# A change to a kernel

A Trainium2 kernel in raw Bass. Each change is traced through the code before it is run; then its result is given, and at the end why.

## The inputs

The reference program's inputs, by name, type and shape:

~~~text
x: float32 [3125, 64]
src: int32 [103125]
dst: int32 [103125]
edge_attr_16: float32 [103125, 16]
edge_attr_8: float32 [103125, 8]
edge_weight: float32 [103125]
L0_gnn_W_rad1: float32 [8, 64]
L0_gnn_b_rad1: float32 [64]
L0_gnn_W_rad2: float32 [64, 64]
L0_gnn_b_rad2: float32 [64]
L0_gnn_W_sph1: float32 [16, 64]
L0_gnn_b_sph1: float32 [64]
L0_gnn_W_sph2: float32 [64, 64]
L0_gnn_b_sph2: float32 [64]
L0_gnn_Wq: float32 [64, 64]
L0_gnn_Wk: float32 [64, 64]
L0_gnn_Wv: float32 [64, 64]
L1_gnn_W1: float32 [64, 128]
L1_gnn_as1: float32 [2, 64]
L1_gnn_ad1: float32 [2, 64]
L1_gnn_b1: float32 [128]
L1_gnn_W2: float32 [128, 128]
L1_gnn_as2: float32 [2, 64]
L1_gnn_ad2: float32 [2, 64]
L1_gnn_b2: float32 [64]
~~~

## The kernel

This version passes the check below. Parts that the changes do not touch are left out, as marked.

~~~python
import concourse.bass as bass
from concourse import mybir
from concourse.alu_op_type import AluOpType as ALU
from contextlib import ExitStack
P = 128
N, D, E = 3125, 64, 103125
NT = -(-N // P)
TAIL = N - (NT - 1) * P
NCH = -(-E // P)
G = 4
STEPS = 4
BODY = G * STEPS
NI = -(-(NCH + NT - 1) // BODY) * BODY
NB = NI // BODY
KB = -(-NI // P)
NIP = KB * P
NG = NI // G
RING = NI // 13
RG = RING // G
HALF = RING // 2
F8, F16 = 8, 16
F = F8 + F16
EP = NIP * P
DST_PAD = 4095
HEADS, HD = 8, 8
NX = 5
H, C = 2, 64
AVG = 32.0
EPS = 1e-5
BIG = 2.0 ** 100
BANK = 512
TG = 5
PL = 65
NS = NT + 3
def gnn(nc, x, src_rows, dst_rows, ew_rows, attrs, w_rad1, b_rad1, w_rad2, b_rad2, w_sph1, b_sph1, w_sph2, b_sph2,
        wq, wk, wv, g1_w, g1_as, g1_ad, g1_b, g2_w, g2_as, g2_ad, g2_b, out):
    f32, bf16, i32 = mybir.dt.float32, mybir.dt.bfloat16, mybir.dt.int32
    ACT = mybir.ActivationFunctionType
    AX = mybir.AxisListType
    ET = mybir.EngineType
    ds = bass.ds
    ctx = ExitStack()
    with ctx:
        def sb(name, shape, dt=f32):
            return ctx.enter_context(nc.sbuf_tensor(name, shape, dt))
        def sem(name):
            return ctx.enter_context(nc.semaphore(name))
        table = nc.dram_tensor("table", [NT * P, P], f32, kind="Internal").ap()
        ds_dram = nc.dram_tensor("ds_dram", [NIP // 8, 2, 8 * P], bf16, kind="Internal").ap()
        iota_f = sb("iota_f", [P, P])
        iota_p = sb("iota_p", [P, 1])
        iota_t = sb("iota_t", [P, NT])
        tile_no = sb("tile_no", [P, NT - 1])
        item_no = sb("item_no", [P, KB])
        ident = sb("ident", [P, P])
        ones = sb("ones", [P, P])
        ones_bf = sb("ones_bf", [PL, P], bf16)
        iota_b = sb("iota_b", [P, P], bf16)
        zeros_bf = sb("zeros_bf", [1, BANK], bf16)
        w_in = sb("w_in", [F, P])
        b_in = sb("b_in", [P, 1])
        w_out = sb("w_out", [P, D])
        b_out2 = sb("b_out2", [PL, 2, D])
        b_part = sb("b_part", [PL, 3, D])
        b_out = sb("b_out", [PL, G, D], bf16)
        w_qkv = sb("w_qkv", [D, 3 * D])
        w1x = sb("w1x", [D, H * C + 4])
        w2x = sb("w2x", [P, H * C + 4])
        att = sb("att", [P, 4, H * C])
        att_prod = sb("att_prod", [P, H * C])
        b1_b = sb("b1_b", [P, H * C])
        b2_b = sb("b2_b", [P, C])
        x1 = sb("x1", [P, NT * D])
        h_in = sb("h_in", [P, NT * H * C])
        stat = sb("stat", [P, 4, NT])
        node_m = sb("node_m", [P, 6, NT * H])
        part3 = h_in[:, 0:3 * NT * D // 2].bitcast(bf16).rearrange("p (s n) -> p s n", s=3)
        asd = sb("asd", [P, NT, 4])
# ... lines 79 to 97 left out
        dl_e = sb("dl_e", [P, NIP])
        hi_e = sb("hi_e", [P, NIP])
        ew_e = sb("ew_e", [P, NIP])
        keep_f = sb("keep_f", [P, KB, P], bf16)
        keep_b = sb("keep_b", [P, KB, P], bf16)
        not_first = sb("not_first", [P, KB, P], bf16)
        not_last = sb("not_last", [P, KB, P], bf16)
        ends = sb("ends", [1, 2, NIP])
        links = sb("links", [1, 4, NIP], bf16)
        runs = sb("runs", [1, 2, NIP])
        carry_c = sb("carry_c", [P, 2 * KB])
        edge_x = sb("edge_x", [P, (H + NX) * NIP])
        l_r = edge_x[:, 0:H * NIP].rearrange("p (h n) -> p h n", h=H)
        ex = edge_x[:, H * NIP:(H + NX) * NIP].rearrange("p (q n) -> p q n", q=NX)
        p_e, l_e, ind_e = ex[:, 0:H, :], ex[:, H:2 * H, :], ex[:, 2 * H, :]
        t_a = edge_x[:, 2 * H * NIP:2 * H * NIP + NT * D]
        kv_rows = edge_x[:, 0:NT * P].rearrange("p (t f) -> p t f", f=P)
        ring = sb("ring", [P, RING, P])
        attrs_t = sb("attrs_t", [F, 2, G * P])
        hid_s = sb("hid_s", [P, 2, G * P])
        bc_d = sb("bc_d", [P, 2, 8 * P], bf16)
        bc_s = sb("bc_s", [P, 2, 8 * P], bf16)
        oh_n = sb("oh_n", [P, 4, G * P], bf16)
        work = sb("work", [P, 2 * STEPS, G * P])
        oh_e, msg = work[:, 0:STEPS, :], work[:, STEPS:2 * STEPS, :]
        oh_b = work[:, 0:STEPS // 2, :].rearrange("p a n -> p (a n)").bitcast(bf16).rearrange("p (j n) -> p j n", j=STEPS)
        msg3 = work[:, STEPS // 2:2 * STEPS, :].rearrange("p a n -> p (a n)").rearrange("p (j s n) -> p j s n", j=STEPS, s=3)
        top_half = lambda t: t.bitcast(bf16)[:, 1::2]
        bc_ds = work[:].rearrange("p a n -> p (a n)").bitcast(bf16).rearrange("p (b n) -> p b n", b=4)
        blk = lambda n: work[:, 2 * n:2 * n + 2, :].rearrange("p a n -> p (a n)")[:, 0:KB * P].rearrange("p (k e) -> p k e", e=P)
        src_r, dst_ri, ew_r, tmp_i = blk(0).bitcast(i32), blk(1).bitcast(i32), blk(2), blk(3).bitcast(i32)
        bf_r = [bc_s[:, n, 0:KB * P] for n in range(2)]
        dst_r = sb("dst_r", [P, KB, P])
        oh_hi = sb("oh_hi", [P, 2, 8 * NS], bf16)
        t12 = sb("t12", [P, 2 * G * D])
        t1, t2 = t12[:, 0:G * D], t12[:, G * D:2 * G * D]
        sel = [t12[:, 0:8 * H * NS], stage[:, 0:8 * H * NS]]
# ... lines 135 to 139 left out
        ps = ctx.enter_context(nc.psum_tensor("ps", [P, 8 * BANK], f32))
        HID = 4 * BANK
        WQ = 6 * BANK
        SUMS = 6 * BANK + NT * H * C - 6 * BANK
        assert SUMS + NT * NX <= 7 * BANK
        consts_made = sem("consts_made")
        consts_f = sem("consts_f")
# ... lines 147 to 163 left out
        achain = sem("achain")
# ... lines 165 to 178 left out
        ring_free = sem("ring_free")
        at_ready = [sem(f"at_ready{i}") for i in range(2)]
        at_free = sem("at_free")
        bd_ready = [sem(f"bd_ready{i}") for i in range(2)]
        bd_free = sem("bd_free")
# ... lines 184 to 186 left out
        chain_s = sem("chain_s")
        hid_mm = sem("hid_mm")
        hs_ready = sem("hs_ready")
        hs_free = sem("hs_free")
        ohn_ready = sem("ohn_ready")
# ... lines 192 to 211 left out
        sd_ready = sem("sd_ready")
        out_ready = sem("out_ready")
        out_done = sem("out_done")
        def load_regs(engine, row, at, n, top):
            _, v = nc.values_load_multi_w_load_instructions(
                row[0:1, ds(at, n)], engines=[engine], min_val=0, max_val=top,
                skip_runtime_bounds_check_because="worked out as a count of at most that many")
            return v
        block = ctx.enter_context(nc.Block())
        @block.sync
        def _(sp):
            sp.dma_start(last_i[:], dst_rows.rearrange("(k p) e -> p k e", p=P)[:, :, P - 1],
                         allow_slow_non_contiguous=True).then_inc(last_in, 16)
            sp.dma_start(x1[:, 0:(NT - 1) * D].rearrange("p (t d) -> p t d", d=D),
                         x[0:(NT - 1) * P, :].rearrange("(t p) d -> p t d", p=P)).then_inc(x_in, 16)
            sp.wait_ge(consts_f, 1)
            sp.dma_start(x1[0:TAIL, (NT - 1) * D:NT * D], x[(NT - 1) * P:N, :]).then_inc(x_in, 16)
            n = 0
            for dst, s in ((w_in[0:F8, 0:D], w_rad1), (w_in[F8:F, D:2 * D], w_sph1),
                           (b_in[0:D, :], b_rad1.rearrange("(d a) -> d a", a=1)),
                           (b_in[D:P, :], b_sph1.rearrange("(d a) -> d a", a=1)),
                           (w_out[0:D, :], w_rad2), (w_out[D:P, :], w_sph2),
                           *((b_out2[32 * s:32 * s + 1, i, :], b.rearrange("(a d) -> a d", a=1))
                             for s in range(3) for i, b in enumerate((b_rad2, b_sph2))),
                           (w_qkv[:, 0:D], wq), (w_qkv[:, D:2 * D], wk), (w_qkv[:, 2 * D:3 * D], wv),
                           (w1x[:, 0:H * C], g1_w), (w2x[:, 0:H * C], g2_w),
                           (att[:, 0, :], g1_as.rearrange("h c -> (h c)").partition_broadcast(P)),
                           (att[:, 1, :], g1_ad.rearrange("h c -> (h c)").partition_broadcast(P)),
                           (att[:, 2, :], g2_as.rearrange("h c -> (h c)").partition_broadcast(P)),
                           (att[:, 3, :], g2_ad.rearrange("h c -> (h c)").partition_broadcast(P)),
                           (b1_b[:], g1_b.partition_broadcast(P)), (b2_b[:], g2_b.partition_broadcast(P))):
                sp.dma_start(dst, s).then_inc(weights_in, 16)
                n += 1
            assert n == N_WEIGHTS
            sp.wait_ge(bfrow_ready, 1)
            sp.sem_inc(bfrow_ready, -1)
            for k in range(KB):
                for s in range(2):
                    sp.dma_start(ds_dram[k * P // 8:(k + 1) * P // 8, s, :].rearrange("a (b e) -> a b e", e=P),
                                 bf_r[s][:, k * P:(k + 1) * P]).then_inc(bfrow_out, 16)
            def write_table(row_out):
                with sp.Fori(0, NT // TG) as i:
                    sp.wait_ge(rows_ready, 1)
                    sp.sem_inc(rows_ready, -1)
                    sp.dma_start(table.rearrange("(t p) f -> p t f", p=P)[:, ds(i * TG, TG), :],
                                 row_out[:, ds(i * TG, TG), :]).then_inc(rows_written, 16)
            write_table(kv_rows)
            sp.wait_ge(bfrow_out, 16 * 2 * KB)
            sp.wait_ge(items_ready, 1)
            sp.sem_inc(items_ready, -1)
            with sp.Fori(0, NB) as it:
                for hb in range(2):
                    sp.wait_ge(bd_free, 1)
                    sp.sem_inc(bd_free, -1)
                    sp.dma_start(bc_d[:, hb, :], ds_dram[ds(it * 2 + hb, 1), 0, :].rearrange("a e -> (a e)")
                                 .partition_broadcast(P)).then_inc(bd_ready[hb], 16)
                    cs = load_regs(ET.SP, c_row, it * BODY + hb * 8, 8, NIP - 1)
                    for gb in range(2):
                        sp.wait_ge(at_free, 1)
                        sp.sem_inc(at_free, -1)
                        for j in range(G):
                            sp.dma_start(attrs_t[:, gb, j * P:(j + 1) * P], attrs[:, ds(cs[gb * G + j] * P, P)]
                                         ).then_inc(at_ready[gb], 16)
            for layer in range(2):
                write_table(h_rows)
                with sp.Fori(0, NI // 32) as it:
                    for b in range(4):
                        sp.wait_ge(bc_free, 1)
                        sp.sem_inc(bc_free, -1)
                        sp.dma_start(bc_ds[:, b, :], ds_dram[ds(it * 4 + b, 1), :, :].rearrange("a s e -> (a s e)")
                                     .partition_broadcast(P)).then_inc(bc_ready[b], 16)
            sp.wait_ge(out_ready, 1)
            sp.sem_inc(out_ready, -1)
            sp.dma_start(out[0:(NT - 1) * P, :].rearrange("(t p) d -> p t d", p=P),
                         t_a[:, 0:(NT - 1) * D].rearrange("p (t d) -> p t d", d=D)).then_inc(out_done, 16)
            sp.dma_start(out[(NT - 1) * P:N, :], t_a[0:TAIL, (NT - 1) * D:NT * D]).then_inc(out_done, 16)
            sp.wait_ge(out_done, 32)
        @block.gpsimd
        def _(pool):
            g = nc.gpsimd
            g.iota(iota_f[:], [[1, P]], base=0, channel_multiplier=0, allow_small_or_imprecise_dtypes=True)
            g.iota(iota_p[:], [[1, 1]], base=0, channel_multiplier=1, allow_small_or_imprecise_dtypes=True)
            g.iota(iota_t[:], [[1, NT]], base=0, channel_multiplier=0, allow_small_or_imprecise_dtypes=True)
            g.iota(tile_no[:], [[1, NT - 1]], base=1, channel_multiplier=0, allow_small_or_imprecise_dtypes=True)
            g.iota(item_no[:], [[P, KB]], base=0, channel_multiplier=1,
                   allow_small_or_imprecise_dtypes=True).then_inc(consts_made, 1)
            pool.wait_ge(cidx_ready, 1)
            pool.sem_inc(cidx_ready, -1)
            for k in range(KB):
                for dst, rows in ((dst_ri, dst_rows), (src_r, src_rows), (ew_r, ew_rows)):
                    g.indirect_dma_start(dst[:, k, :], None, rows, bass.IndirectOffsetOnAxis(c_idx[:, k:k + 1], 0)
                                         ).then_inc(rows_gathered, 16)
            pool.sem_inc(ring_free, RG)
            pool.wait_ge(rows_t, 1)
            def pass_on(layer, turn, q):
                turns = layer * (NI // RING) + turn
                pool.wait_ge(g_sem[q % 4], turns * (16 * G * RG // 4) + 16 * G * (q // 4 + 1))
                pool.sem_inc(gathered, 1)
            with pool.Fori(0, 3) as layer:
                pool.wait_ge(rows_written, 16 * (NT // TG))
                pool.sem_inc(rows_written, -(16 * (NT // TG)))
                with pool.Fori(0, NI // RING) as turn:
                    for q in range(RG):
                        if q % (RG // 2) == 0:
                            s0 = q * G
                            g.tensor_copy(idx[:, s0:s0 + HALF], src_e[:, ds(turn * RING + s0, HALF)]
                                          ).then_inc(idx_staged, 1)
                            pool.wait_ge(idx_staged, 1)
# ... lines 320 to 332 left out
        def _(act):
            a = nc.scalar
            def evacuate(width, row_out, first, n_side, side):
                with act.Fori(0, NT // TG) as i:
                    act.wait_ge(stage_mm, 1)
                    act.sem_inc(stage_mm, -1)
                    a.copy(xT[0:width, :], ps[0:width, 0:TG * P]).then_inc(xT_ready, 1)
                    act.wait_ge(proj_mm, 1)
                    act.sem_inc(proj_mm, -1)
                    pr = ps[:, 2 * BANK:2 * BANK + TG * 256].rearrange("p (t f) -> p t f", f=256)
                    a.copy(row_out[:, ds(i * TG, TG), :], pr[:, :, first:first + P]).then_inc(rows_ready, 1)
                    o = 0 if first else P
                    a.copy(side[:, ds(i * TG * n_side, TG * n_side)].rearrange("p (t f) -> p t f", f=n_side),
                           pr[:, :, o:o + n_side]).then_inc(proj_free, 1)
                act.drain().then_inc(proj_done, 1)
            def sqrt_var():
                act.wait_ge(var_ready, 1)
                act.sem_inc(var_ready, -1)
                a.activation(stat[:, 2, :], stat[:, 1, :], ACT.Sqrt).then_inc(sd_ready, 1)
            evacuate(D, kv_rows, D, D, t_a)
            def silu(gb):
                act.wait_ge(hid_mm, 1)
                act.sem_inc(hid_mm, -1)
                act.sem_inc(at_free, 1)
                act.wait_ge(hs_free, 1)
                act.sem_inc(hs_free, -1)
                a.activation(hid_s[:, gb, :], ps[:, HID + gb * BANK:HID + (gb + 1) * BANK], ACT.Silu,
                             bias=b_in[:, 0:1]).then_inc(hs_ready, 1)
            act.wait_ge(weights_in, 16 * N_WEIGHTS)
            act.sem_inc(at_free, 2)
            with act.Fori(0, NG // 2) as it:
                silu(0)
                silu(1)
            sqrt_var()
            for layer in range(2):
                evacuate(D if layer == 0 else P, h_rows, 0, 4, asd[:, :, :].rearrange("p t f -> p (t f)"))
                for h in range(H):
                    act.wait_ge(shift_ready, 1)
                    act.sem_inc(shift_ready, -1)
                    a.activation(l_r[:, h, :], l_r[:, h, :], ACT.Exp).then_inc(exp_ready, 1)
                act.wait_ge(shift_ready, 1)
                act.sem_inc(shift_ready, -1)
                a.activation(node_m[:, 4:6, :], node_m[:, 2:4, :], ACT.Exp).then_inc(exp_nodes, 1)
            sqrt_var()
        @block.vector
        def _(dve):
            v = nc.vector
            def link(ins, n=1):
                ins.then_inc(chain, 1)
                dve.wait_ge(chain, 1)
                dve.sem_inc(chain, -1)
            v.memset(x1[:, (NT - 1) * D:NT * D], 0.0)
            v.memset(w_in[:], 0.0)
            v.memset(b_out[:], 0.0)
            v.memset(b_out2[:], 0.0)
# ... lines 388 to 417 left out
            v.tensor_copy(t_row[:], ps[0:1, 0:NIP])
            v.tensor_copy(c_row[:], ps[0:1, 2 * BANK:2 * BANK + NIP]).then_inc(tr_done, 1)
            dve.wait_ge(weights_in, 16 * N_WEIGHTS)
            link(v.tensor_tensor(b_part[:, 0, :], b_out2[:, 0, :], b_out2[:, 1, :], ALU.add))
            for s in range(2):
# ... lines 423 to 431 left out
            def stage_tiles(inp, width):
                with dve.Fori(0, NT // TG) as i:
                    dve.wait_ge(in_ready, 1)
                    dve.sem_inc(in_ready, -1)
                    v.tensor_copy(stage[:, 0:TG * width], inp[:, ds(i * TG * width, TG * width)]
                                  ).then_inc(stage_ready, 1)
            dve.wait_ge(x_in, 32)
# ... lines 439 to 441 left out
            dve.sem_inc(proj_done, -1)
            def split3(srcv, dst3, r0, r1):
                link(v.tensor_copy(dst3[0], srcv))
                link(v.tensor_tensor(r0, srcv, dst3[0], ALU.subtract))
                link(v.tensor_copy(dst3[1], r0))
                link(v.tensor_tensor(r1, r0, dst3[1], ALU.subtract))
                return v.tensor_copy(dst3[2], r1)
            hf = NT * D // 2
# ... lines 450 to 459 left out
            v.tensor_copy(bf_r[1], tmp_i[:].rearrange("p k e -> p (k e)")).then_inc(bfrow_ready, 1)
            def to_edges(dst):
                dve.sem_inc(tr_ready, 1)
                dve.wait_ge(tr_mm, 1)
                dve.sem_inc(tr_mm, -1)
                return v.tensor_copy(dst, ps[:, 2 * BANK:2 * BANK + NIP])
            link(to_edges(dl_e[:]))
            link(v.tensor_copy(tmp_r[:], src_r[:]))
# ... lines 468 to 472 left out
            link(to_edges(ew_e[:]))
            def mask(dst, a_, b_):
                link(v.tensor_tensor(dst, a_, b_, ALU.not_equal))
                link(v.tensor_scalar(dst, dst, -BIG, None, ALU.mult))
            mask(keep_f[:, :, 1:P], dst_r[:, :, 1:P], dst_r[:, :, 0:P - 1])
            mask(keep_b[:, :, 0:P - 1], dst_r[:, :, 1:P], dst_r[:, :, 0:P - 1])
# ... lines 479 to 482 left out
            link(last)
            def to_rows(dst, a_, b_):
                v.tensor_copy(carry_c[:, 0:KB], a_)
                v.tensor_copy(carry_c[:, KB:2 * KB], b_).then_inc(ends_ready, 1)
                dve.wait_ge(ends_mm, 1)
                dve.sem_inc(ends_mm, -1)
                v.tensor_copy(dst[:, 0, :], ps[0:1, 0:NIP])
                return v.tensor_copy(dst[:, 1, :], ps[0:1, 2 * BANK:2 * BANK + NIP])
            link(to_rows(ends, dst_r[:, :, 0], dst_r[:, :, P - 1]))
            carry = ends
            e0, e1 = ends[:, 0, :], ends[:, 1, :]
            R = NIP
            link(v.tensor_tensor(runs[:, 1, 0:R - 1], t_row[:, 1:R], t_row[:, 0:R - 1], ALU.not_equal))
            def link_mask(dst, a_, b_):
                link(v.tensor_tensor(runs[:, 0, 0:R - 1], a_, b_, ALU.not_equal))
                link(v.tensor_tensor(runs[:, 0, 0:R - 1], runs[:, 0, 0:R - 1], runs[:, 1, 0:R - 1], ALU.max))
                link(v.tensor_scalar(dst, runs[:, 0, 0:R - 1], -BIG, None, ALU.mult))
            link_mask(links[:, 0, 1:R], e1[:, 0:R - 1], e1[:, 1:R])
            link_mask(links[:, 1, 0:R - 1], e0[:, 1:R], e0[:, 0:R - 1])
# ... lines 502 to 510 left out
            dve.sem_inc(parts_ready, 1)
            def one_hot_nodes(o, hb, half):
                return v.tensor_scalar(oh_n[:, o, :], bc_d[:, hb, half * G * P:(half + 1) * G * P], iota_p[:, 0:1],
                                       None, ALU.is_equal)
            def step0(gi, slot, j, make=None, finish=True, chain_on=True):
                b = WQ + (j % 2) * BANK
                jn, jp = (j + 1) % STEPS, (j - 1) % STEPS
                g3 = lambda t: t.rearrange("p (g d) -> p g d", d=D)
                rows = ring[:, ds(slot * G, G), :] if chain_on else None
                rest = lambda q: v.tensor_tensor(msg3[:, jp, q + 1, :], msg3[:, jp, q, :],
                                                 top_half(msg3[:, jp, q, :]), ALU.subtract)
# ... lines 522 to 552 left out
                if chain_on:
                    dve.wait_ge(chain, 1)
                    dve.sem_inc(chain, -1)
                    v.tensor_tensor(alw[:].rearrange("p (g h) -> p g h", h=HEADS),
                                    al[:].rearrange("p (g h) -> p g h", h=HEADS),
                                    ew_e[:, ds(gi * G, G)].unsqueeze(2).to_broadcast([P, G, HEADS]), ALU.mult
                                    ).then_inc(chain, 1)
                if make is not None:
                    for i in range(G):
                        v.tensor_scalar(oh_b[:, jn, i * P:(i + 1) * P], iota_b[:],
                                        dl_e[:, ds(make * BODY + jn * G + i, 1)], None, ALU.is_equal)
                if chain_on:
                    dve.wait_ge(chain, 1)
# ... lines 566 to 572 left out
            RB = RG // STEPS
# ... lines 574 to 588 left out
            step0(None, None, 0, chain_on=False)
            def layer_norm(dst, srcv):
                s3 = lambda t: t.rearrange("p (t d) -> p t d", d=D)
                bc = lambda t: t.unsqueeze(2).to_broadcast([P, NT, D])
# ... lines 593 to 607 left out
            for layer in range(2):
# ... lines 609 to 615 left out
                link(split3(a_src, [as3[:, s, :, :] for s in range(3)],
                            r0[:, 0:n].rearrange("p (h t) -> p h t", h=H), r1[:, 0:n].rearrange("p (h t) -> p h t", h=H)))
                split3(asd[:, :, H:2 * H], [ad3[:].rearrange("p (t h s) -> p s t h", h=H, s=3)[:, s] for s in range(3)],
                       r0[:, 0:n].rearrange("p (t h) -> p t h", h=H), r1[:, 0:n].rearrange("p (t h) -> p t h", h=H)
                       ).then_inc(parts_ready, 1)
                dve.sem_inc(sel_free, 2)
                def make1(b, hb):
                    dve.wait_ge(bc_ready[b], 16)
                    dve.sem_inc(bc_ready[b], -16)
                    v.tensor_scalar(oh_n8(hb), bc_ds[:, b, 0:8 * P], iota_p[:, 0:1], None, ALU.is_equal)
                    v.tensor_scalar(bc_s[:, hb, :], bc_ds[:, b, 8 * P:16 * P], iota_p[:, 0:1], None, ALU.is_equal
                                    ).then_inc(sel_oh, 1)
                def tile_hot(c8, hb):
                    v.tensor_tensor(hi8(hb)[:, :, 0:NT],
                                    hi_e[:, ds(c8 * 8, 8)].unsqueeze(2).to_broadcast([P, 8, NT]),
                                    iota_t[:].unsqueeze(1).to_broadcast([P, 8, NT]), ALU.is_equal).then_inc(hi_made, 1)
                def pick(hb):
                    o = WQ + hb * BANK
                    dve.wait_ge(hi_made, 1)
                    dve.sem_inc(hi_made, -1)
                    dve.wait_ge(sel_mm, 1)
                    dve.sem_inc(sel_mm, -1)
                    v.tensor_tensor(sel[hb].rearrange("p (g h t) -> p g h t", g=8, h=H),
                                    ps[:, o:o + 8 * H * NS].rearrange("p (g h t) -> p g h t", g=8, h=H),
                                    hi8(hb).unsqueeze(2).to_broadcast([P, 8, H, NS]), ALU.mult).then_inc(chain, 1)
                def logits(c8, hb):
                    dve.wait_ge(chain, 1)
                    dve.sem_inc(chain, -1)
                    dve.sem_inc(sel_free, 1)
                    v.tensor_reduce(l_e[:, :, ds(c8 * 8, 8)], sel[hb].rearrange("p (g h t) -> p h g t", g=8, h=H),
                                    AX.X, ALU.add)
                def step1(c8, b):
                    pick(b % 2)
                    make1(b, b % 2)
                    logits(c8, b % 2)
                    tile_hot(c8 + 2, b % 2)
                dve.sem_inc(bc_free, 4)
                for hb in range(2):
                    make1(hb, hb)
                    tile_hot(hb, hb)
                for b in range(2, 4):
                    step1(b - 2, b)
                with dve.Fori(1, NI // 32) as it:
                    for b in range(4):
                        step1(it * 4 + b - 2, b)
                for hb in range(2):
                    pick(hb)
                    logits(NI // 8 - 2 + hb, hb)
                dve.wait_ge(bc_free, 4)
                dve.sem_inc(bc_free, -4)
                link(v.memset(l_e[:, :, NI:NIP], 0.0))
                v.scalar_tensor_tensor(l_e[:], l_e[:], 0.2, l_e[:], ALU.mult, ALU.max).then_inc(lrow_ready, 1)
                for h in range(H):
                    dve.wait_ge(lrow_mm, 1)
                    dve.sem_inc(lrow_mm, -1)
                    link(v.tensor_copy(l_r[:, h, :], ps[:, 2 * h * BANK:2 * h * BANK + NIP]))
                for h in range(H):
                    lr = l_r[:, h, :]
# ... lines 674 to 703 left out
                    dve.sem_inc(tr_mm, -1)
                    link(v.tensor_tensor(l_e[:, h, :], ps[:, 2 * BANK:2 * BANK + NIP], ind_e, ALU.mult))
                    dve.wait_ge(prow_mm, 1)
                    dve.sem_inc(prow_mm, -1)
                    link(v.tensor_copy(p_e[:, h, :], ps[:, 0:NIP]))
                dve.sem_inc(acc_free, 1)
                with dve.Fori(0, NI // RING) as turn:
                    with dve.Fori(0, RG // STEPS) as r:
                        for j in range(STEPS):
# ... lines 713 to 715 left out
                            for i in range(G):
                                v.tensor_scalar(oh_e[:, j, i * P:(i + 1) * P], iota_f[:], dl_e[:, ds(at + i, 1)],
                                                None, ALU.is_equal)
                            dve.wait_ge(gathered, 1)
                            dve.sem_inc(gathered, -1)
                            v.tensor_tensor(msg[:, j, :].rearrange("p (g h c) -> p g h c", g=G, h=H),
                                            ring[:, ds(r * BODY + j * G, G), :].rearrange("p g (h c) -> p g h c", h=H),
                                            p_e[:, :, ds(at, G)].rearrange("p h g -> p g h").unsqueeze(3)
                                            .to_broadcast([P, G, H, C]), ALU.mult).then_inc(msg_ready, 1)
                th = lambda q: node_m[:, q, :].rearrange("p (t h) -> p t h", h=H)
# ... lines 726 to 759 left out
        def _(pe):
# ... lines 761 to 763 left out
            pe.sem_inc(cnt_ready, -1)
            t.matmul(ps[:, 0:NT - 1], ones[:], cnt[:], start=True, stop=True).then_inc(cs_ready, 1)
            pe.wait_ge(tc_ready, 1)
            pe.sem_inc(tc_ready, -1)
            def columns_to_rows(a_, b_):
                for k in range(KB):
                    t.matmul(ps[0:1, k * P:(k + 1) * P], a_[:, k:k + 1], ident[:], start=True, stop=True)
                for k in range(KB):
                    last = t.matmul(ps[0:1, 2 * BANK + k * P:2 * BANK + (k + 1) * P], b_[:, k:k + 1], ident[:],
                                    start=True, stop=True)
                return last
            columns_to_rows(t_col, c_col).then_inc(tcrow_mm, 1)
# ... lines 776 to 778 left out
            def project(width, rhs, n):
                with pe.Fori(0, NT // TG) as i:
# ... lines 781 to 790 left out
                    for q in range(TG):
                        o = 2 * BANK + q * 256
                        last = t.matmul(ps[:, o:o + n], xT[0:width, q * P:(q + 1) * P], rhs, start=True, stop=True)
                    last.then_inc(proj_mm, 1)
                pe.wait_ge(in_ready, 1)
                pe.sem_inc(in_ready, -1)
            pe.wait_ge(weights_in, 16 * N_WEIGHTS)
            pe.sem_inc(proj_free, 1)
            project(D, w_qkv[:], 3 * D)
            def rows_to_columns():
                pe.wait_ge(tr_ready, 1)
                pe.sem_inc(tr_ready, -1)
                for k in range(KB):
                    last = t.transpose(ps[:, 2 * BANK + k * P:2 * BANK + (k + 1) * P], tmp_r[:, k, :], ident[:])
                last.then_inc(tr_mm, 1)
            def carries_to_columns():
                pe.wait_ge(carry_ready, 1)
                pe.sem_inc(carry_ready, -1)
                for q in range(2):
                    for k in range(KB):
                        last = t.matmul(ps[:, q * KB + k:q * KB + k + 1], ends[0:1, q, k * P:(k + 1) * P],
                                        ones[0:1, 0:1], start=True, stop=True)
                last.then_inc(carry_mm, 1)
            pe.wait_ge(proj_free, 1)
            pe.sem_inc(proj_free, -1)
            for n in range(4):
                rows_to_columns()
            pe.wait_ge(ends_ready, 1)
            pe.sem_inc(ends_ready, -1)
            columns_to_rows(carry_c[:, 0:KB], carry_c[:, KB:2 * KB]).then_inc(ends_mm, 1)
            carries_to_columns()
            rows_to_columns()
            pe.wait_ge(parts_ready, 1)
            pe.sem_inc(parts_ready, -1)
            def zero(n_banks):
                for b in range(n_banks):
                    last = t.matmul(ps[:, b * BANK:(b + 1) * BANK], zeros_bf[0:1, 0:P], zeros_bf[:], start=True, stop=True)
                return last
            def hidden(gb):
                pe.wait_ge(at_ready[gb], 16 * G)
                pe.sem_inc(at_ready[gb], -(16 * G))
                t.matmul(ps[:, HID + gb * BANK:HID + (gb + 1) * BANK], w_in[:], attrs_t[:, gb, :], start=True, stop=True
                         ).then_inc(hid_mm, 1)
            def edge_weights(gi, j):
                b = WQ + (j % 2) * BANK
                pe.wait_ge(wq_free, 1)
                pe.sem_inc(wq_free, -1)
                pe.wait_ge(hs_ready, 1)
                pe.sem_inc(hs_ready, -1)
                t.matmul(ps[:, b:b + G * D], ones_bf[:], b_out[:].rearrange("a g d -> a (g d)"), start=True, stop=False,
                         skip_group_check=True)
                for i in range(G):
                    last = t.matmul(ps[:, b + i * D:b + (i + 1) * D], hid_s[:, j % 2, i * P:(i + 1) * P], w_out[:],
                                    start=False, stop=True, skip_group_check=True)
                last.then_inc(hs_free, 1)
                tiles = load_regs(ET.PE, t_row, gi * G, G, NT - 1)
                pe.wait_ge(ohn_ready, 1)
                pe.sem_inc(ohn_ready, -1)
                if j % 2 == 1:
                    pe.sem_inc(bd_free, 1)
                for i in range(G):
                    o = b + G * D + i * D
                    for s in range(3):
                        last = t.matmul(ps[:, o:o + D], oh_n[:, j, i * P:(i + 1) * P], part3[:, s, ds(tiles[i] * D, D)],
                                        start=(s == 0), stop=(s == 2), skip_group_check=True)
                last.then_inc(wq_ready, 1)
            def scatter0(gi, j):
                pe.wait_ge(msg_ready, 1)
                pe.sem_inc(msg_ready, -1)
                tiles = load_regs(ET.PE, t_row, gi * G, G, NT - 1)
                for i in range(G):
                    for s in range(3):
                        last = t.matmul(ps[:, ds(tiles[i] * D, D)], oh_b[:, j, i * P:(i + 1) * P],
                                        top_half(msg3[:, j, s, i * D:(i + 1) * D]),
                                        start=False, stop=True, skip_group_check=True)
                last.then_inc(oh_free, 1)
            pe.sem_inc(bd_free, 2)
            pe.sem_inc(hs_free, 2)
            for j in range(STEPS):
                hidden(j % 2)
                if j == 0:
                    pe.wait_ge(ohn_ready, 1)
                    pe.sem_inc(ohn_ready, -1)
                    pe.sem_inc(ohn_ready, 1)
                    zero(4)
                if j >= 1:
                    edge_weights(j - 1, j - 1)
                if j >= 3:
                    scatter0(j - 3, j - 3)
            with pe.Fori(1, NB) as it:
                for j in range(STEPS):
                    hidden(j % 2)
                    edge_weights(it * STEPS + j - 1, (j - 1) % STEPS)
                    scatter0(it * STEPS + j - 3, (j - 3) % STEPS)
            edge_weights(NG - 1, STEPS - 1)
            scatter0(NG - 3, STEPS - 3)
            scatter0(NG - 2, STEPS - 2)
            scatter0(NG - 1, STEPS - 1)
            pe.wait_ge(acc_free, 1)
            pe.sem_inc(acc_free, -1)
            pe.sem_inc(proj_free, 1)
            for layer in range(2):
                project(D if layer == 0 else P, w1x[:] if layer == 0 else w2x[:], H * C + 4)
                pe.wait_ge(parts_ready, 1)
                pe.sem_inc(parts_ready, -1)
                def select(c8, hb):
                    b = WQ + hb * BANK
                    pe.wait_ge(sel_free, 1)
                    pe.sem_inc(sel_free, -1)
                    pe.wait_ge(sel_oh, 1)
                    pe.sem_inc(sel_oh, -1)
                    pe.sem_inc(bc_free, 1)
                    tiles = load_regs(ET.PE, t_row, c8 * 8, 8, NT - 1)
                    for i in range(8):
                        terms = ps[:, b + i * H * NS:b + (i + 1) * H * NS].rearrange("p (h t) -> p h t", h=H)
                        for s in range(3):
                            t.matmul(terms[:, :, 0:NT], bc_s[:, hb, i * P:(i + 1) * P], as3[:, s, :, :],
                                     start=(s == 0), stop=(s == 2))
                        last = t.matmul(terms[:, :, NT:NS], oh_n8(hb)[:, i * P:(i + 1) * P],
                                        ad3[:, ds(tiles[i] * (H * 3), H * 3)].rearrange("p (h s) -> p h s", h=H),
                                        start=True, stop=True)
                    last.then_inc(sel_mm, 1)
                with pe.Fori(0, NB) as it:
                    for hb in range(2):
                        select(it * 2 + hb, hb)
                pe.wait_ge(sel_free, 2)
                pe.sem_inc(sel_free, -2)
                pe.wait_ge(lrow_ready, 1)
                pe.sem_inc(lrow_ready, -1)
                for h in range(H):
                    for k in range(KB):
                        last = t.transpose(ps[:, (2 * h) * BANK + k * P:(2 * h) * BANK + (k + 1) * P],
                                           l_e[:, h, k * P:(k + 1) * P], ident[:])
                    last.then_inc(lrow_mm, 1)
# ... lines 925 to 937 left out
                zero(7)
                with pe.Fori(0, NI // RING) as turn:
                    with pe.Fori(0, RG // STEPS) as r:
                        for j in range(STEPS):
                            pe.wait_ge(msg_ready, 1)
                            pe.sem_inc(msg_ready, -1)
                            pe.sem_inc(ring_free, 1)
                            at = turn * RING + r * BODY + j * G
                            tiles = load_regs(ET.PE, t_row, at, G, NT - 1)
                            for i in range(G):
                                o = i * P
                                t.matmul(ps[:, ds(tiles[i] * P, P)], oh_e[:, j, o:o + P], msg[:, j, o:o + P],
                                         start=False, stop=True, skip_group_check=True)
                                last = t.matmul(ps[:, ds(tiles[i] * NX + SUMS, NX)], oh_e[:, j, o:o + P],
                                                ex[:, :, ds(at + i, 1)], start=False, stop=True, skip_group_check=True)
                            last.then_inc(oh_free, 1)
                pe.wait_ge(acc_free, 1)
                pe.sem_inc(acc_free, -1)
N_WEIGHTS = 23
def kernel(**inputs):
    import numpy as np
    import concourse.bacc as bacc
    from concourse.bass_utils import run_bass_kernel_spmd as run
    def rows(a, pad):
        full = np.full((NIP * P,), pad, a.dtype)
        full[:E] = a
        return full.reshape(NIP, P)
    a = {k: np.ascontiguousarray(v) for k, v in inputs.items()}
    attrs = np.zeros((F, EP), a["edge_attr_8"].dtype)
    attrs[:F8, :E] = a["edge_attr_8"].T
    attrs[F8:, :E] = a["edge_attr_16"].T
    arrays = {"x": a["x"], "src_rows": rows(a["src"], 0), "dst_rows": rows(a["dst"], DST_PAD),
              "ew_rows": rows(a["edge_weight"], 0), "attrs": attrs}
    for k in ("W_rad1", "b_rad1", "W_rad2", "b_rad2", "W_sph1", "b_sph1", "W_sph2", "b_sph2", "Wq", "Wk", "Wv"):
        arrays[k] = a["L0_gnn_" + k]
    for k in ("W1", "as1", "ad1", "b1", "W2", "as2", "ad2", "b2"):
        arrays[k] = a["L1_gnn_" + k]
    nc = bacc.Bacc("TRN2", target_bir_lowering=False, num_devices=1)
    args = [nc.dram_tensor(k, v.shape, mybir.dt.from_np(v.dtype), kind="ExternalInput").ap() for k, v in arrays.items()]
    out = nc.dram_tensor("out", (N, D), mybir.dt.float32, kind="ExternalOutput").ap()
    gnn(nc, *args, out)
    r = run(nc, [arrays], core_ids=[0])
    return r.results[0]["out"]
~~~

## The check

Each version is built for the chip and then run in the instruction-level simulator with its race detector on. The run must end, and the outputs must be finite and agree with the reference within bounds. A version can fail by a data race, a semaphore race, a deadlock, NaN or inf, wrong values, a read of memory that it has not written, or a refusal by the build. The simulator fills memory that was never written with NaN and refuses most reads of bytes that still belong to an earlier tile.

## Change 1, to the kernel above

~~~diff
--- before.py
+++ after.py
@@ -57,7 +57,7 @@
         ones_bf = sb("ones_bf", [PL, P], bf16)
         iota_b = sb("iota_b", [P, P], bf16)
         zeros_bf = sb("zeros_bf", [1, BANK], bf16)
-        w_in = sb("w_in", [F, P])
+        w_in = sb("w_in", [64, P])
         b_in = sb("b_in", [P, 1])
         w_out = sb("w_out", [P, D])
         b_out2 = sb("b_out2", [PL, 2, D])
@@ -113,7 +113,7 @@
         t_a = edge_x[:, 2 * H * NIP:2 * H * NIP + NT * D]
         kv_rows = edge_x[:, 0:NT * P].rearrange("p (t f) -> p t f", f=P)
         ring = sb("ring", [P, RING, P])
-        attrs_t = sb("attrs_t", [F, 2, G * P])
+        attrs_t = sb("attrs_t", [64, 2, 2 * P])
         hid_s = sb("hid_s", [P, 2, G * P])
         bc_d = sb("bc_d", [P, 2, 8 * P], bf16)
         bc_s = sb("bc_s", [P, 2, 8 * P], bf16)
@@ -227,7 +227,8 @@
             sp.wait_ge(consts_f, 1)
             sp.dma_start(x1[0:TAIL, (NT - 1) * D:NT * D], x[(NT - 1) * P:N, :]).then_inc(x_in, 16)
             n = 0
-            for dst, s in ((w_in[0:F8, 0:D], w_rad1), (w_in[F8:F, D:2 * D], w_sph1),
+            for dst, s in (*((w_in[32 * i:32 * i + F8, 0:D], w_rad1) for i in range(2)),
+                           *((w_in[32 * i + F8:32 * i + F, D:2 * D], w_sph1) for i in range(2)),
                            (b_in[0:D, :], b_rad1.rearrange("(d a) -> d a", a=1)),
                            (b_in[D:P, :], b_sph1.rearrange("(d a) -> d a", a=1)),
                            (w_out[0:D, :], w_rad2), (w_out[D:P, :], w_sph2),
@@ -270,7 +271,8 @@
                         sp.wait_ge(at_free, 1)
                         sp.sem_inc(at_free, -1)
                         for j in range(G):
-                            sp.dma_start(attrs_t[:, gb, j * P:(j + 1) * P], attrs[:, ds(cs[gb * G + j] * P, P)]
+                            r0 = 32 * (j // 2)
+                            sp.dma_start(attrs_t[r0:r0 + F, gb, (j % 2) * P:(j % 2 + 1) * P], attrs[:, ds(cs[gb * G + j] * P, P)]
                                          ).then_inc(at_ready[gb], 16)
             for layer in range(2):
                 write_table(h_rows)
@@ -356,7 +358,9 @@
                 act.sem_inc(at_free, 1)
                 act.wait_ge(hs_free, 1)
                 act.sem_inc(hs_free, -1)
-                a.activation(hid_s[:, gb, :], ps[:, HID + gb * BANK:HID + (gb + 1) * BANK], ACT.Silu,
+                a.activation(hid_s[:, gb, :].rearrange("p (b n) -> p b n", b=2),
+                             ps[:, HID:HID + 2 * BANK].rearrange("p (b n) -> p b n", b=2)[:, :, gb * 2 * P:(gb + 1) * 2 * P],
+                             ACT.Silu,
                              bias=b_in[:, 0:1]).then_inc(hs_ready, 1)
             act.wait_ge(weights_in, 16 * N_WEIGHTS)
             act.sem_inc(at_free, 2)
@@ -829,8 +833,11 @@
             def hidden(gb):
                 pe.wait_ge(at_ready[gb], 16 * G)
                 pe.sem_inc(at_ready[gb], -(16 * G))
-                t.matmul(ps[:, HID + gb * BANK:HID + (gb + 1) * BANK], w_in[:], attrs_t[:, gb, :], start=True, stop=True
-                         ).then_inc(hid_mm, 1)
+                for i in range(2):
+                    o = HID + i * BANK + gb * 2 * P
+                    last = t.matmul(ps[:, o:o + 2 * P], w_in[32 * i:32 * i + F, :], attrs_t[32 * i:32 * i + F, gb, :],
+                                    start=True, stop=True)
+                last.then_inc(hid_mm, 1)
             def edge_weights(gi, j):
                 b = WQ + (j % 2) * BANK
                 pe.wait_ge(wq_free, 1)
@@ -953,7 +960,7 @@
                             last.then_inc(oh_free, 1)
                 pe.wait_ge(acc_free, 1)
                 pe.sem_inc(acc_free, -1)
-N_WEIGHTS = 23
+N_WEIGHTS = 25
 def kernel(**inputs):
     import numpy as np
     import concourse.bacc as bacc
~~~

### Trace

1. The diff, hunk by hunk.
   - `w_in` grows from 24 to 64 partitions, still 128 columns.
   - `attrs_t` goes from [24, 2, 512] to [64, 2, 256].
   - The weight list loads w_rad1 and w_sph1 twice, at rows 0 and 32 of `w_in`.
   - The attrs loads pick row block `r0 = 32 * (j // 2)` and column block `j % 2`; they raise `at_ready[gb]`.
   - `silu` reads half `gb` of both banks HID and HID+BANK (banks 4 and 5) and writes `hid_s[:, gb, :]`.
   - `hidden` issues two matmuls, from rows 0 and 32, into banks 4 and 5, half `gb`; `hid_mm` rises on the second.
   - `N_WEIGHTS` becomes 25.

2. Weight count. The list has w_rad1 ×2, w_sph1 ×2, two halves of b_in, two of w_out, 3×2 rows of b_out2, three of w_qkv, w1x and w2x, four of att, b1_b and b2_b: 4+2+2+6+3+2+4+2 = 25. `assert n == N_WEIGHTS` holds, and every consumer waits on `16 * N_WEIGHTS` = 400. Closed.

3. Are all bytes of `w_in` that the matmuls read written? `v.memset(w_in[:], 0.0)` covers all 64 rows. The DMAs then fill rows 0-7 and 32-39 in columns 0-63, and rows 8-23 and 40-55 in columns 64-127. The matmuls read `w_in[32 * i:32 * i + F, :]`, rows 0-23 and 32-55, whose remaining quarters hold the zeros. The DMAs come after `sp.wait_ge(consts_f, 1)`; the line raising it is left out, but the same memset is the one that had to precede the old loads into this buffer. PE waits on `weights_in` before projecting. No gap in the printed lines.

4. `attrs_t`, first trip, gb=0. Columns `cs[0..3]` land as j=0: rows 0-23, columns 0-127; j=1: rows 0-23, columns 128-255; j=2: rows 32-55, columns 0-127; j=3: rows 32-55, columns 128-255. Each DMA is [24, 128] on both sides. Four of them give 64, which equals `pe.wait_ge(at_ready[gb], 16 * G)`. Rows 24-31 and 56-63 are never written, and no matmul reads them. The buffer is halved per partition, so space is not a question.

5. Operand legality. Stationary and moving operands both start at partition 0 or both at 32, with K=24, which fits one 32-row strip; the Trainium skill's TensorE page allows row tiles at 0/32/64/96. Each output is 256 fp32 columns inside a single bank: bank 4 or 5, columns 0-255 or 256-511. Two different row tiles of one tiling mode must not write one bank and quadrant at once; here i=0 goes to bank 4 and i=1 to bank 5. Between consecutive `hidden` calls, row tile 0 stays on bank 4 and row tile 1 on bank 5, so this hazard does not arise.

6. Do the values line up? `ps[:, HID:HID + 2 * BANK]` viewed as b=2, n=512 and cut at `gb * 2 * P:(gb + 1) * 2 * P` gives 0:256 or 256:512 of each bank. The output view of `hid_s[:, gb, :]` is b=2, n=256. Edge group i sits at b=i//2, n=(i%2)*128, hence at column i*128, where `hid_s[:, j % 2, i * P:(i + 1) * P]` takes it. Every matmul has start and stop set, so the clearing of written-bits in the neighbouring half leaves that half's data alone. The arithmetic is unchanged.

7. Does one increment cover two matmuls? `last.then_inc(hid_mm, 1)` sits on the second; the TensorE page of the Trainium skill states that matmuls complete in program order, so the first has landed too. Closed by that.

8. What now keeps PE's writes and ACT's reads of banks 4 and 5 apart? Before, gb=0 used bank 4 and gb=1 bank 5, so PE could fill one while ACT read the other. Now each step touches both banks. By hand:
   - `act.sem_inc(at_free, 2)` lets SP load both gb=0 and gb=1 before any silu.
   - PE j=0: `hidden(0)` writes banks 4 and 5, columns 0-255, and raises `hid_mm` to 1. It then waits on `ohn_ready` and runs `zero(4)` on banks 0-3.
   - ACT: `silu(0)` takes `hid_mm`, raises `at_free`, takes one of the two credits from `pe.sem_inc(hs_free, 2)`, and starts reading columns 0-255 of banks 4 and 5.
   - PE j=1: `hidden(1)` waits only for `pe.wait_ge(at_ready[gb], 16 * G)` with gb=1, already loaded, and writes columns 256-511 of banks 4 and 5.
   The first wait of PE on silu's end is `pe.wait_ge(hs_ready, 1)` inside `edge_weights(0, 0)`, issued after `hidden(1)`. So nothing printed orders silu(0)'s read against hidden(1)'s write.

9. Could `at_ready[1]` or `ohn_ready` carry the order indirectly? The first load into gb=1 consumes the second of the initial `at_free` credits, given before the loop of silus. `ohn_ready` follows the node one-hots from `bc_d`, made by `one_hot_nodes` out of `iota_p`, with no operand of silu's; its increment is in left-out step0 lines, but the j=0 step has no preceding hidden result to consume before `edge_weights(0, 0)`. No edge from silu(0)'s end is visible.

10. A middle trip, step s in `pe.Fori(1, NB)`. Before `hidden(s)`, PE has finished `edge_weights(s-2)`, whose `hs_ready` shows silu(s-2) complete, and `scatter0(s-4)`. The loads for step s need an `at_free` raised in silu(s-2). Silu(s-1), released by hidden(s-1), is not among these, and its `hs_ready` is taken in `edge_weights(s-1)`, after `hidden(s)`. The overlap of hidden(s) with silu(s-1) therefore recurs on all trips up to s = NG-1; the final silu has no later hidden.

11. Are the bytes themselves overwritten early? Hidden(2) reuses half 0 and follows `edge_weights(0, 0)`, so silu(0) has read it. Bytes are disjoint between adjacent steps, and values stay right if only bytes count. However, the PSUM page of the Trainium skill says a TensorE write and a ScalarE read in the same bank and quadrant collide even at disjoint columns, raising PSUM_COLLISION with wrong read data. Both accesses here span all 128 partitions, so they share every quadrant of both banks.

12. Deadlock or semaphore trouble? Increments and waits per step keep their counts: `at_ready` 64, `hid_mm` 1, `hs_ready` 1, `hs_free` 1. Nothing new there.

13. Weighing. Shapes, counts, layout and operand rules close. The standing fault is step 8: PE writes banks 4 and 5 while ACT may be reading them, with no ordering, on nearly every step. The forecast is a race reported as a PSUM bank conflict, first met at hidden(1) against silu(0). The remaining doubt is whether the detector compares by bank or by bytes; by bytes alone the version would pass.

Verdict before the run: it fails with a data race (chance of passing: 22 in 100).

### Result

The version failed with a data race.

~~~text
PsumBankConflict: PSUM bank conflict (core 0): PE WRITE(ps) and the earlier Activation READ(ps) both use PSUM bank 4, partitions 0-31, and nothing orders them: the earlier instruction is Activation instruction #16 and engine PE is only synchronized with Activation instructions through #15.
Prior Instruction I-839 : ACT Activation out=[dt.float32@hid_s_set:[[1024, 128], [1, 512]]] in=[dt.float32@ps_set+2048:[[4096, 128], [512, 2], [1, 256]], dt.float32@b_in_set:[[1, 128], [1, 1]], 1, 0] func=ActivationFunctionType.Silu  update:S[hs_ready]++1
Current Instruction I-3690 :  PE Matmult out=[dt.float32@ps_set+2304:[[4096, 128], [1, 256]]] in=[dt.float32@attrs_t_set+256:[[512, 24], [1, 256]], dt.float32@w_in_set:[[128, 24], [1, 128]]] start_tensor_calc=True stop_tensor_calc=True tile_size=(32, 128) tile_position=(0, 0) 
~~~

## Trying a fix

Step 8 of the trace found it: I-839 is silu(0) reading bank 4, and I-3690, at ps+2304, is hidden(1)'s first matmul. Step 10 covers later trips. Moving `edge_weights` before `hidden` supplies its existing `hs_ready` wait in both loops, while keeping the two row tiles.

~~~diff
--- before.py
+++ after.py
@@ -875,4 +875,6 @@
             pe.sem_inc(hs_free, 2)
             for j in range(STEPS):
+                if j >= 1:
+                    edge_weights(j - 1, j - 1)
                 hidden(j % 2)
                 if j == 0:
@@ -881,12 +883,10 @@
                     pe.sem_inc(ohn_ready, 1)
                     zero(4)
-                if j >= 1:
-                    edge_weights(j - 1, j - 1)
                 if j >= 3:
                     scatter0(j - 3, j - 3)
             with pe.Fori(1, NB) as it:
                 for j in range(STEPS):
+                    edge_weights(it * STEPS + j - 1, (j - 1) % STEPS)
                     hidden(j % 2)
-                    edge_weights(it * STEPS + j - 1, (j - 1) % STEPS)
                     scatter0(it * STEPS + j - 3, (j - 3) % STEPS)
             edge_weights(NG - 1, STEPS - 1)
~~~

Every hidden(s) now follows the `hs_ready` wait for silu(s-1), so banks 4 and 5 have no overlapping PE write and ACT read. Counts stay unchanged. The risk is a deadlock: edge_weights(s-1) must not need hidden(s). A later `bc_d` load already needs an earlier `bd_free`, and the attrs loads before it need only hidden of that same earlier step, so no cycle appears. Left-out `step0` lines leave a little doubt. Chance of passing: 89 in 100.

The patched version passed the check.

The run bears out the cause: `hs_ready` before `hidden` ends the report. It was not run on a chip. The patch adds more order than needed: `hidden` now also follows the `wq_free` and `ohn_ready` waits and all of `edge_weights`; by the code, moving only the `hs_ready` wait and its decrement ahead would do, though that was not run. The forecast's "Every hidden(s)" excepts hidden(0), by `if j >= 1:`. Its deadlock argument leaned partly on left-out `step0` lines.

## Why change 1 failed

Between two engines in PSUM, the check's rule is per bank and quadrant, not per byte. The PSUM page agrees: a TensorE write and a ScalarE read overlapping in one bank and quadrant collide even at disjoint columns, so a chip would be harmed where they overlap in time (not run). Before the change each `silu` read one bank, the next `hidden` wrote the other, and PE came back to a bank only after an `hs_ready` wait for its reader.

The trace in hindsight. The forecast was right. Step 8 decided it, and step 11 supplied the bank rule at disjoint columns. The weight count of 25 and the four loads making 64 recount correctly. Step 9 leaned on left-out lines for `ohn_ready`, and step 3 on the unseen raise of `consts_f`. The result settles step 13's doubt: between these two engines the check compares by bank, as the disjoint columns were still reported. It also confirms step 9 for this pair. The recurrence in step 10 follows from the code but was not shown by itself: the failing run stopped at the first pair, and the patched version, which passed, orders both loops at once.

To carry over. When a change alters which PSUM banks two engines access, recheck by whole bank and quadrant, not by columns, that wherever they share one, the later access is ordered after the completion of the other engine's earlier access.
